# A change to a kernel

A Trainium2 kernel in raw Bass for eight cores. Each change is traced through the code before it is run; then its result is given, and at the end why.

## The inputs

From the reference program:

~~~python
kernel_name = 'mk_seq_postln_d1_jaxref_2048_c16edf'
def setup_inputs(seed: int = 0):
    np.random.seed(seed)
    _w = jnp.asarray
    def _L0_attn_setup():
        import jax, jax.numpy as jnp
        import numpy as np
        N_HEAD = 16
        N_KV_HEAD = 4
        WINDOW = 256
        ROPE_BASE = 10000.0
        def _rotate_half(x):
            h = x.shape[-1] // 2
            return jnp.concatenate([-x[..., h:], x[..., :h]], axis=-1)
        def _rope_cos_sin(T, D):
            inv_freq = 1.0 / ROPE_BASE ** (jnp.arange(0, D, 2, dtype=jnp.float32) / D)
            t = jnp.arange(T, dtype=jnp.float32)
            freqs = t[:, None] * inv_freq[None, :]
            emb = jnp.concatenate([freqs, freqs], axis=-1)
            return (jnp.cos(emb)[None, None], jnp.sin(emb)[None, None])
        def _masks(T, w):
            tq = jnp.arange(T)
            tk = jnp.arange(T)
            causal = tk[None, :] <= tq[:, None]
            i_blk = tq // w * w
            k_start = jnp.maximum(0, i_blk - w // 2)
            upper = tq - (i_blk - k_start)
            local = (tk[None, :] >= k_start[:, None]) & (tk[None, :] <= upper[:, None])
            return (causal, local)
        key = jax.random.key(seed)
        k0, k1, k2, k3, k4 = jax.random.split(key, 5)
        B, T, C = (1, 2048, 2048)
        D = C // N_HEAD
        s = 0.02
        return {'x': jax.random.normal(k0, (B, T, C), dtype=jnp.float32), 'wq': jax.random.normal(k1, (C, N_HEAD * D), dtype=jnp.float32) * s, 'wk': jax.random.normal(k2, (C, N_KV_HEAD * D), dtype=jnp.float32) * s, 'wv': jax.random.normal(k3, (C, N_KV_HEAD * D), dtype=jnp.float32) * s, 'wo': jax.random.normal(k4, (C, C), dtype=jnp.float32) * s}
    _L0_attn_in = _L0_attn_setup()
    def _L0_ffn_setup():
        import jax, jax.numpy as jnp
        import numpy as np
        LN_EPS = 1e-05
        L2_EPS = 1e-12
        def _l2norm(v, axis):
            n = jnp.sqrt(jnp.sum(v * v, axis=axis, keepdims=True))
            return v / jnp.maximum(n, L2_EPS)
        key = jax.random.key(seed)
        ks = jax.random.split(key, 4)
        B, N, D, E, S, H = (8, 2048, 2048, 16, 128, 512)
        x = jax.random.normal(ks[0], (B, N, D), dtype=jnp.float32)
        mu = jax.random.normal(ks[1], (D, E, S), dtype=jnp.float32) / np.sqrt(D)
        W1 = jax.random.normal(ks[2], (E, D, H), dtype=jnp.float32) * np.sqrt(2.0 / D)
        W2 = jax.random.normal(ks[3], (E, H, D), dtype=jnp.float32) * np.sqrt(2.0 / (H + D))
        return {'x': x, 'gamma': jnp.ones((D,), jnp.float32), 'beta': jnp.zeros((D,), jnp.float32), 'mu': mu, 'scale': jnp.ones((1,), jnp.float32), 'W1': W1, 'b1': jnp.zeros((E, H), jnp.float32), 'W2': W2, 'b2': jnp.zeros((E, D), jnp.float32)}
    _L0_ffn_in = _L0_ffn_setup()
    _d = {
        "L0_attn_x": _L0_attn_in["x"],
        "L0_attn_wq": _L0_attn_in["wq"],
        "L0_attn_wk": _L0_attn_in["wk"],
        "L0_attn_wv": _L0_attn_in["wv"],
        "L0_attn_wo": _L0_attn_in["wo"],
        "L0_ffn_gamma": _L0_ffn_in["gamma"],
        "L0_ffn_beta": _L0_ffn_in["beta"],
        "L0_ffn_mu": _L0_ffn_in["mu"],
        "L0_ffn_scale": _L0_ffn_in["scale"],
        "L0_ffn_W1": _L0_ffn_in["W1"],
        "L0_ffn_b1": _L0_ffn_in["b1"],
        "L0_ffn_W2": _L0_ffn_in["W2"],
        "L0_ffn_b2": _L0_ffn_in["b2"],
    }
    _x0 = _d["L0_attn_x"]
    _d["L0_attn_x"] = jax.random.normal(jax.random.fold_in(jax.random.key(seed), 1), (16, 2048, 2048), dtype=_x0.dtype)
    del _x0
    return _d
~~~

## The kernel

This version passes the check below. Parts that the changes do not touch are left out, as marked.

~~~python
import numpy as np
import ml_dtypes
import contextlib
import concourse.bass as bass
import concourse.mybir as mybir
from concourse.bass_utils import run_bass_kernel_spmd
F32 = mybir.dt.float32
BF16 = mybir.dt.bfloat16
F16 = mybir.dt.float16
U8 = mybir.dt.uint8
AF = mybir.ActivationFunctionType
ALU = mybir.AluOpType
AX = mybir.AxisListType
BF = ml_dtypes.bfloat16
T = 2048
C = 2048
NH = 16
NKV = 4
NE = 16
HH = 512
NCH = 16
NELEM = 2
# ... lines 23 to 25 left out
def host_constants():
# ... lines 27 to 36 left out
    return dict(
        cs=np.ascontiguousarray(np.stack([cos.astype(np.float16), sin.astype(np.float16)])),
        tri=np.ascontiguousarray(tri),
        ident=np.eye(128, dtype=BF),
# ... lines 41 to 51 left out
def window_items(i):
    G = i // 2
    outs = [("o", i - 1, nt, dg) for nt in range(2) for dg in range(4)] if i else []
# ... lines 55 to 74 left out
def attention_plan():
# ... lines 76 to 79 left out
    def tick():
# ... lines 81 to 83 left out
        for _, step in due:
# ... lines 85 to 157 left out
    def alone(items):
        for item in items:
            for _ in pieces(item):
# ... lines 161 to 178 left out
    alone([("o", 15, nt, dg) for nt in range(2) for dg in range(4)])
# ... lines 180 to 185 left out
    def new(self, name, n):
        if n <= self.value.get(name, 0):
            return False
        self.value[name] = n
        return True
def build_program():
# ... lines 192 to 194 left out
    IN, MID = "ExternalInput", "Internal"
    d_x = dram("x", [NELEM, T, C], F32, IN)
    d_xT = dram("xT_r", [NELEM * 4, 4, 128, 2048], F32, IN)
    d_qkv = dram("wqkv_r", [NSLAB, 128, 2048], F32, IN)
    d_wo = dram("wo", [C, C], F32, IN)
    d_mu = dram("mu_r", [NE, 128, 2048], F32, IN)
    d_w1 = dram("W1_r", [NE, 4, 128, 2048], F32, IN)
    d_w2 = dram("W2_r", [NE, 4, 128, 2048], F32, IN)
    d_b1 = dram("b1_r", [128, NE * 4], F32, IN)
    d_b2 = dram("b2", [NE, C], F32, IN)
    d_gam = dram("gamma", [1, C], F32, IN)
    d_bet = dram("beta", [1, C], F32, IN)
    d_scale = dram("scale", [1, 1], F32, IN)
    d_cs = dram("cs", [2, 128, T], F16, IN)
    d_tri = dram("tri", [128, 128], BF16, IN)
    d_id = dram("ident", [128, 128], BF16, IN)
    d_out = dram("out", [NELEM, T, C], F32, "ExternalOutput")
    d_x1 = dram("x1sp", [NELEM, T, C], F32, MID)
    d_xln = dram("xlnsp", [NELEM, T, C], BF16, MID)
    d_et = dram("etsp", [NCH, 128, 2048], BF16, MID)
    d_qkvc = dram("wqkv_c", [NSLAB, 128, 2048], BF16, MID)
    d_muc = dram("mu_c", [NE, 128, 2048], BF16, MID)
    d_w1c = dram("w1_c", [NE, 4, 128, 2048], BF16, MID)
    d_w2c = dram("w2_c", [NE, 4, 128, 2048], BF16, MID)
    st = contextlib.ExitStack()
    with st:
# ... lines 221 to 223 left out
        def v(off, dtype, cols):
            esz = {F32: 4, BF16: 2, F16: 2}[dtype]
            assert off % 4 == 0 and off + cols * esz <= TOTAL, (off, cols)
            return AR[:, off:off + cols * esz].bitcast(dtype)
        WO, XT, RING, RP, QB = 0, 65536, 81920, 94208, 102400
        KT, VA, OT, LOC = 120832, 137216, 153856, 170240
        Y, XL, GAM, EB, CONST = 174336, 190720, 194816, 203008, 218880
# ... lines 231 to 253 left out
        ident = v(CONST, BF16, 128)
# ... lines 255 to 262 left out
        rs = v(CONST + 1232, F32, 2)
        nb = v(CONST + 1240, F32, 1)
# ... lines 265 to 277 left out
        RE, RMU, RXL, MISC = 0, 65536, 131072, 196608
        Eg = v(RE, BF16, 32768).rearrange("p (g n c) -> p g n c", g=8, n=16)
        sout = [v(RE + e * 4096, BF16, 2048) for e in range(NE)]
        slab = [v(RMU + i * 4096, BF16, 2048) for i in range(16)]
        mu_pair = [v(RMU + i * 32768, BF16, 16384).rearrange("p (e c s) -> p e c s", e=8, c=16)
                   for i in range(2)]
        siT = [v(RMU + 40960 + i * 8192, BF16, 4096).rearrange("p (c s) -> p c s", c=16)
               for i in range(3)]
        rx = [v(RXL + n * 4096, BF16, 2048) for n in range(NCH)]
        xlnT = [v(212992, BF16, 2048), v(208896, BF16, 2048)]
        etst = v(204800, BF16, 2048)
        hv = [v(MISC + i * 1024, BF16, 512) for i in range(2)]
# ... lines 290 to 296 stand in the diff
        pr16 = [b.bitcast(BF16) for b in pr]
# ... lines 298 to 303 stand in the diff
        slabs = slab_order()
        slab_no = {x: k for k, x in enumerate(slabs)}
# ... lines 306 to 356 left out
        def e_free(i, h):
            H = i * 16 + h
            return 2 * H if h < 2 and i % 4 == 0 else 2 * (H - 1)
        def sl_count(el, j):
            return 16 * (el * (1 + len(range(j, 128, 10)) if j < 10 else el) + 1)
# ... lines 362 to 367 stand in the diff
                 "b_tx", "b_lg", "b_te", "b_dp", "b_ws", "b_th", "b_cb", "b_E", "b_et", "b_si", "b_h", "b_g",
# ... lines 369 to 375 stand in the diff
        S = {n: E(nc.semaphore(n)) for n in names}
        block = E(nc.Block())
        @block.tensor
        def _(e):
# ... lines 380 to 395 left out
            for p in plan:
                if p[0] in "kq":
                    _, G, s, x = p
# ... lines 399 to 402 left out
                    for c in range(4 * x, 4 * x + 4):
                        m = e.matmul(out=pr[b], lhsT=w[:, c * 128:(c + 1) * 128],
                                     rhs=xT[:, c * 512:(c + 1) * 512], start=c == 0, stop=c == NCH - 1)
                    if x == 3:
                        m.then_inc(S["pr"], 1)
                elif p[0] == "v":
                    _, G, kv, a = p
                    b = bank(p[:-1])
                    w = slab_in(G, "v", kv)
                    for c in range(NCH):
                        if c % 4 == 0 and new(f"D_xT{c // 4}", 16 * (G + 1)):
                            e.wait_ge(S[f"D_xT{c // 4}"], 16 * (G + 1))
                        m = e.matmul(out=pr[b][:, a * 128:(a + 1) * 128],
                                     lhsT=xT[:, c * 512 + a * 128:c * 512 + (a + 1) * 128],
                                     rhs=w[:, c * 128:(c + 1) * 128], start=c == 0, stop=c == NCH - 1)
                    if a == 3:
                        m.then_inc(S["pr"], 1)
                elif p[0] == "s":
                    _, i, h, ch = p
# ... lines 422 to 436 left out
                elif p[0] == "pv":
                    _, i, h, q = p
# ... lines 439 to 449 left out
                    for j in range(end + 1):
                        o = j * 256 + (128 if q and j <= 2 * w else 0)
                        m = e.matmul(out=ob[q][:, 0:129], lhsT=eb[:, o:o + 128], rhs=vaug[:, j, kv, 0:129],
                                     start=j == 0, stop=j == end)
                    if w > 0 and q == 0:
                        m = e.matmul(out=ob[q][:, 256:385], lhsT=lc[0], rhs=vaug[:, 2 * w - 1, kv, 0:129],
                                     start=True, stop=True)
                    elif w > 0:
                        o = (2 * w - 1) * 256 + 128
                        e.matmul(out=ob[q][:, 256:385], lhsT=eb[:, o:o + 128], rhs=vaug[:, 2 * w - 1, kv, 0:129],
                                 start=True, stop=False)
                        m = e.matmul(out=ob[q][:, 256:385], lhsT=lc[1], rhs=vaug[:, 2 * w, kv, 0:129],
                                     start=False, stop=True)
                    m.then_inc(S["pv"], 1)
                elif p[0] == "t":
                    _, i, pair = p
                    val = 2 * (i * 16 + pair * 2 + 1) + 2
# ... lines 467 to 469 left out
                    for x in range(4):
                        m = e.transpose(pr16[b][:, x * 128:(x + 1) * 128],
                                        osv[pair % 2][:, x * 128:(x + 1) * 128], ident)
                    m.then_inc(S["pr"], 1)
                elif p[0] == "o":
                    _, i, nt, dg, x = p
# ... lines 476 to 478 left out
                    for h in range(4 * x, 4 * x + 4):
                        if new("oT", i * 8 + h // 2 + 1):
                            e.wait_ge(S["oT"], i * 8 + h // 2 + 1)
                        m = e.matmul(out=pr[b], lhsT=oT[i % 2][:, nt, h, :],
                                     rhs=wo[h][:, dg * 512:(dg + 1) * 512], start=h == 0, stop=h == NH - 1)
                    if x == 3:
                        m.then_inc(S["pr"], 1)
                elif p[0] == "m" and p[2] < 2:
                    _, e_, hf = p
                    n = mu_no["m", e_]
                    b = bank(p[:-1])
                    if new("musq", 2 * n - 1 + hf):
                        e.wait_ge(S["musq"], 2 * n - 1 + hf)
                    for c in range(8):
                        m = e.matmul(out=pr[b][:, 0:128], lhsT=ones, rhs=musq[:, c * 128:(c + 1) * 128],
                                     start=hf == 0 and c == 0, stop=hf == 1 and c == 7)
                    m.then_inc(S["pr" if hf else "mu1"], 1)
            for el in range(NELEM):
                def turn_x(n, hf):
                    if new(f"D_rx{n}", 16 * (2 * el + 1)):
                        e.wait_ge(S[f"D_rx{n}"], 16 * (2 * el + 1))
                    if n > 0:
                        if new("b_xt", el * 32 + (n - 1) * 2 + hf + 1):
                            e.wait_ge(S["b_xt"], el * 32 + (n - 1) * 2 + hf + 1)
# ... lines 503 to 510 stand in the diff
                    m.then_inc(S["b_tx"], 1)
                def logits(n, pair):
# ... lines 513 to 515 left out
                    for j in range(pair * 8, pair * 8 + 8):
                        if new(f"D_sl{j}", sl_count(el, j)):
                            e.wait_ge(S[f"D_sl{j}"], sl_count(el, j))
                    if n > 0:
                        val = el * 32 + (n - 1) * 2 + pair + 1
                        if new("b_E", val):
# ... lines 522 to 527 stand in the diff
                                         lhsT=xlnT[n % 2][:, c * 128:(c + 1) * 128],
                                         rhs=mu_pair[pair][:, s * 4:s * 4 + 4, c, :],
                                         start=c == 0, stop=c == NCH - 1)
                    m.then_inc(S["b_lg"], 1)
                def turn_e(n, hf):
                    val = el * 32 + n * 2 + hf + 1
# ... lines 534 to 537 left out
                            e.wait_ge(S["b_et"], val - 2)
                    elif el == 0:
# ... lines 540 to 545 stand in the diff
                                        Eg[:, s // 2, n, (s % 2) * 128:(s % 2 + 1) * 128], ident)
                    m.then_inc(S["b_te"], 1)
                def disp(gp, cp):
                    b = cp % 2
                    n_ = el * 64 + gp * 8 + cp
                    val = el * 32 + (32 if gp > 3 else 31)
                    if new("b_E", val):
                        e.wait_ge(S["b_E"], val)
                    if gp == 0 and cp < 2:
                        if new("b_xt", el * 32 + 32):
                            e.wait_ge(S["b_xt"], el * 32 + 32)
                    elif new("b_si", n_ - 1):
                        e.wait_ge(S["b_si"], n_ - 1)
                    for s in range(2):
                        c = cp * 2 + s
                        for n in range(NCH):
                            m = e.matmul(out=ob[b][:, s * 256:(s + 1) * 256],
                                         lhsT=rx[n][:, c * 128:(c + 1) * 128], rhs=Eg[:, gp, n, :],
                                         start=n == 0, stop=n == NCH - 1)
                    m.then_inc(S["b_dp"], 1)
                def w1(e_):
# ... lines 567 to 592 stand in the diff
                        e.wait_ge(S["b_g"], el * 16 + e_ + 1)
                    if e_ == 0 and new("b_et", el * 32 + 32):
                        e.wait_ge(S["b_et"], el * 32 + 32)
# ... lines 596 to 602 stand in the diff
                            if e_ > 0 and new("b_so", (el * 16 + e_ - 1) * 4 + dg + 1):
                                e.wait_ge(S["b_so"], (el * 16 + e_ - 1) * 4 + dg + 1)
                            m = e.matmul(out=so[dg], lhsT=hT[e_ % 2][:, c * 128:(c + 1) * 128],
                                         rhs=slab[k % 10][:, dg * 512:(dg + 1) * 512], start=c == 0, stop=c == 3)
                        m.then_inc(S["b_ws"], 1)
                turn_x(0, 0)
                turn_x(0, 1)
                for n in range(NCH):
                    if n + 1 < NCH:
                        turn_x(n + 1, 0)
                    logits(n, 0)
                    if n + 1 < NCH:
# ... lines 615 to 619 left out
                        turn_e(n - 1, 1)
                for cp in range(8):
# ... lines 622 to 654 stand in the diff
                        m.then_inc(S["b_cb"], 1)
        @block.scalar
        def _(e):
            new = Passed().new
            e.wait_ge(S["const"], 1)
            for p in plan:
                if p[0] in "kq" and p[-1] == 3:
# ... lines 662 to 667 left out
                    e.activation(out=qraw[(r - 1) % 2], in_=pr[(n - 1) % 2], func=AF.Copy).then_inc(S["qraw"], 1)
                elif p[0] == "v" and p[-1] == 3:
                    _, G, kv, _a = p
# ... lines 671 to 675 left out
                    e.activation(out=vaug[:, g * 4:g * 4 + 4, kv, 0:128],
                                 in_=pr[(n - 1) % 2].rearrange("p (t d) -> p t d", t=4),
                                 func=AF.Copy).then_inc(S["vst"], 1)
                elif p[0] == "s":
                    _, i, h, ch = p
# ... lines 681 to 691 left out
                elif p[0] == "t":
                    _, i, pair = p
# ... lines 694 to 698 left out
                    e.activation(out=oT[i % 2][:, :, pair * 2:pair * 2 + 2, :],
                                 in_=pr16[(n - 1) % 2][:, 0:512].rearrange("p (a h d) -> p a h d", a=2, h=2),
                                 func=AF.Copy).then_inc(S["oT"], 1)
                elif p[0] == "ln2":
                    _, i, nt = p
                    el, n, L = i // 8, (i % 8) * 2 + nt, ln_no[i, nt]
                    e.wait_ge(S["nb"], L)
                    e.activation(out=yv[nt], in_=yv[nt], func=AF.Identity, bias=nb,
                                 scale=rs[:, 0:1]).then_inc(S["yn"], 1)
                    e.wait_ge(S["yn"], L)
                    e.dma_start(out=d_x1[el, n * 128:(n + 1) * 128, :], in_=yv[nt]).then_inc(S[f"D_x1st{nt}"], 16)
# ... lines 710 to 715 left out
            for el in range(NELEM):
                def expo(n, pair):
                    val = el * 32 + n * 2 + pair + 1
# ... lines 719 to 722 left out
                    if el and new("b_cb", el * 64):
                        e.wait_ge(S["b_cb"], el * 64)
                    e.activation(out=Eg[:, pair * 4:pair * 4 + 4, n, :],
                                 in_=sc[pair].rearrange("p (g c) -> p g c", g=4), func=AF.Exp,
                                 bias=negS, scale=rn[el][:, n:n + 1],
                                 accum_out=rsp[:, n, pair:pair + 1]).then_inc(S["b_E"], 1)
                def evict_e(n, hf):
# ... lines 730 to 735 stand in the diff
                        if new("b_cs", el * 32 + n * 2):
                            e.wait_ge(S["b_cs"], el * 32 + n * 2)
                    e.activation(out=etst[:, hf * 1024:(hf + 1) * 1024], in_=pr16[hf],
                                 func=AF.Copy).then_inc(S["b_et"], 1)
                def evict_d(gp, cp):
                    n = el * 64 + gp * 8 + cp + 1
                    if new("b_dp", n):
                        e.wait_ge(S["b_dp"], n)
                    if gp < 3 and new("b_lg", el * 32 + 32):
                        e.wait_ge(S["b_lg"], el * 32 + 32)
                    if gp > 2 and new("b_ws", el * 128 + (2 * (gp - 3) + 1) * 8 + 4):
                        e.wait_ge(S["b_ws"], el * 128 + (2 * (gp - 3) + 1) * 8 + 4)
                    e.activation(out=siT[gp % 3][:, cp * 2:cp * 2 + 2, :],
# ... lines 749 to 782 stand in the diff
                        evict_e(n - 1, 0)
                    expo(n, 1)
                    if n:
                        evict_e(n - 1, 1)
                for cp in range(8):
# ... lines 788 to 808 stand in the diff
            nd = 0
            e.memset(mhalf, -0.5)
# ... lines 811 to 818 left out
            def ln_stats(L, s6):
                nonlocal nd
                if new("yn", L - 1):
                    e.wait_ge(S["yn"], L - 1)
# ... lines 823 to 835 left out
            def ln_bias(L):
                e.wait_ge(S["pow"], L)
                e.tensor_scalar(out=nb, in0=mv[:, 0:1], scalar1=rs[:, 0:1], scalar2=-1.0,
                                op0=ALU.mult, op1=ALU.mult).then_inc(S["nb"], 1)
# ... lines 840 to 856 left out
            for p in plan:
                if p[0] in "kq" and p[-1] == 3:
                    kind, G, s, _ = p
# ... lines 860 to 881 left out
                elif p[0] == "pv":
                    _, i, h, q = p
                    H, w, pair, r = i * 16 + h, i % 8, h // 2, rec[q]
                    blk = osv[pair % 2][:, (q * 2 + h % 2) * 128:(q * 2 + h % 2 + 1) * 128]
                    P = i * 8 + pair
                    e.wait_ge(S["pv"], 2 * H + q + 1)
                    free = pr_no["t", (P - 2) // 8, (P - 2) % 8] if P >= 2 else 0
                    if w == 0:
                        e.reciprocal(out=r[:, 0:1], in_=ob[q][:, 128:129]).then_inc(S["dv"], 1)
# ... lines 891 to 894 left out
                        e.tensor_scalar(out=blk, in0=ob[q][:, 0:128], scalar1=r[:, 0:1], scalar2=2.0,
                                        op0=ALU.mult, op1=ALU.mult).then_inc(S["os"], 1)
                    else:
                        e.reciprocal(out=r, in_=ob[q][:, 128:385:256]).then_inc(S["dv"], 1)
                        nd += 1
                        e.wait_ge(S["dv"], nd)
                        e.tensor_scalar(out=gpv[q], in0=ob[q][:, 0:128], scalar1=r[:, 0:1], scalar2=None,
# ... lines 902 to 906 left out
                        e.scalar_tensor_tensor(out=blk, in0=ob[q][:, 256:384], scalar=r[:, 1:2], in1=gpv[q],
                                               op0=ALU.mult, op1=ALU.add).then_inc(S["os"], 1)
                elif p[0] == "o" and p[-1] == 3:
                    _, i, nt, dg, _x = p
                    n, R = pr_no[p[:-1]], res_no[p[:-1]]
                    y = yv[nt][:, dg * 512:(dg + 1) * 512]
                    if new("pr", n):
                        e.wait_ge(S["pr"], n)
                    if new(f"D_y{nt}", 16 * (i + 1)):
                        e.wait_ge(S[f"D_y{nt}"], 16 * (i + 1))
                    e.tensor_tensor(out=y, in0=pr[(n - 1) % 2], in1=y, op=ALU.add).then_inc(S["res"], 1)
                    e.wait_ge(S["res"], R)
                    e.bn_stats(out=st6[:, dg * 6:(dg + 1) * 6], in_=y).then_inc(S["dv"], 1)
# ... lines 920 to 924 left out
                elif p[0] == "ln3":
                    _, i, nt = p
                    el, n, L = i // 8, (i % 8) * 2 + nt, ln_no[i, nt]
                    e.wait_ge(S["yn"], L)
# ... lines 929 to 932 left out
                    e.scalar_tensor_tensor(out=xlv, in0=yv[nt], scalar=rs[:, 1:2], in1=gamv, op0=ALU.mult,
# ... lines 934 to 943 left out
                elif p[0] == "m":
                    _, e_, hf = p
                    n = mu_no["m", e_]
                    if hf < 2:
                        if new("D_muld", 16 * n):
                            e.wait_ge(S["D_muld"], 16 * n)
                        if hf:
# ... lines 951 to 953 left out
                        x = mus[:, hf * 1024:(hf + 1) * 1024]
# ... lines 955 to 966 left out
                                        op=ALU.mult).then_inc(S["mus"], 1)
                elif p[0] == "end":
# ... lines 969 to 975 stand in the diff
                    if n > 1:
                        if new("b_lg", el * 32 + (n - 2) * 2 + 2):
                            e.wait_ge(S["b_lg"], el * 32 + (n - 2) * 2 + 2)
# ... lines 979 to 988 stand in the diff
                    val = el * 32 + n * 2 + hf + 1
                    if new("b_et", val):
                        e.wait_ge(S["b_et"], val)
# ... lines 992 to 999 stand in the diff
                        copy_x(n + 1, 1)
# ... lines 1001 to 1003 left out
                sum_e(NCH - 1, 0)
                sum_e(NCH - 1, 1)
# ... lines 1006 to 1015 left out
                nd += 1
# ... lines 1017 to 1023 stand in the diff
                    for dg in range(4):
                        e.tensor_tensor(out=sout[e_][:, dg * 512:(dg + 1) * 512], in0=so[dg],
                                        in1=b2v[e_ % 2][:, dg * 512:(dg + 1) * 512],
                                        op=ALU.add).then_inc(S["b_so"], 1)
                e.wait_ge(S["b_rsi"], el + 1)
                L0 = N_LN + el * 16
                for n in range(NCH):
# ... lines 1031 to 1041 stand in the diff
                        e.bn_stats(out=s6[:, dg * 6:(dg + 1) * 6], in_=y).then_inc(S["dv"], 1)
                        nd += 1
                        if n and dg == 0:
                            ln_stats(L0 + n, (st6, st6b)[(n - 1) % 2])
# ... lines 1046 to 1051 stand in the diff
            new = Passed().new
            e.wait_ge(S["const"], 1)
# ... lines 1054 to 1071 left out
            for p in plan:
# ... lines 1073 to 1085 left out
                elif p[0] == "s" and p[3] == chunks(p[1] % 8) - 1:
                    _, i, h, ch = p
# ... lines 1088 to 1103 left out
                elif p[0] == "ln1":
                    L = ln_no[p[1:]]
                    e.wait_ge(S["stat"], L)
                    e.tensor_tensor(out=rs, in0=pw, in1=mhalf, op=ALU.pow).then_inc(S["pow"], 1)
# ... lines 1108 to 1122 left out
                elif p[0] == "m" and p[2] == 2 and p[1] + 1 < NE and p[1] != 3:
# ... lines 1124 to 1129 left out
            for L in range(N_LN + 1, N_LN + 33):
                e.wait_ge(S["stat"], L)
                e.tensor_tensor(out=rs, in0=pw, in1=mhalf, op=ALU.pow).then_inc(S["pow"], 1)
        @block.sync
        def _(e):
            new = Passed().new
            e.dma_start(out=ident, in_=d_id).then_inc(S["D_const"], 16)
# ... lines 1137 to 1163 left out
            def load_y(i, nt):
                el, n = i // 8, (i % 8) * 2 + nt
                e.dma_start(out=yv[nt], in_=d_x[el, n * 128:(n + 1) * 128, :]).then_inc(S[f"D_y{nt}"], 16)
            def load_mu_slab(el, j):
                e.dma_start(out=slab[j], in_=d_muc[j]).then_inc(S[f"D_sl{j}"], 16)
            def load_xln(el, n):
                e.dma_start(out=rx[n], in_=d_xln[el, n * 128:(n + 1) * 128, :]).then_inc(S[f"D_rx{n}"], 16)
            for p in plan:
# ... lines 1172 to 1181 left out
                elif p[0] == "ln3":
                    _, i, nt = p
                    el, n, L = i // 8, (i % 8) * 2 + nt, ln_no[i, nt]
                    e.wait_ge(S["xg"], L)
                    if i < 15:
                        e.wait_ge(S[f"D_x1st{nt}"], 16 * (i + 1))
# ... lines 1188 to 1193 left out
                elif p[0] == "end":
# ... lines 1195 to 1197 left out
                    for j in range(9):
                        load_mu_slab(0, j)
                    e.wait_ge(S["pv"], 512)
                    for j in range(9, 16):
                        load_mu_slab(0, j)
                    e.wait_ge(S["D_xlst"], 16 * 16)
                    for n in range(5):
                        load_xln(0, n)
# ... lines 1206 to 1209 left out
            for nt in range(2):
                e.wait_ge(S[f"D_x1st{nt}"], 256)
            for n in range(5, NCH):
                load_xln(0, n)
            for el in range(NELEM):
                def store_et(n):
                    e.wait_ge(S["b_et"], el * 32 + n * 2 + 2)
                    e.dma_start(out=d_et[n], in_=etst).then_inc(S["D_etst"], 16)
# ... lines 1218 to 1224 stand in the diff
                            e.wait_ge(S["b_lg"], el * 32 + 32)
                        if new("D_pre", 512):
                            e.wait_ge(S["D_pre"], 512)
                    elif new("b_ws", el * 128 + k - 9):
                        e.wait_ge(S["b_ws"], el * 128 + k - 9)
                    e.dma_start(out=slab[k % 10], in_=src).then_inc(S[f"D_sl{k % 10}"], 16)
# ... lines 1231 to 1273 stand in the diff
def _stage_weights(inputs):
    def f32(name):
# ... lines 1276 to 1280 left out
    w1 = f32("L0_ffn_W1").reshape(NE, 4, 4, 128, HH).transpose(0, 1, 3, 2, 4)
    w = dict(
        wqkv_r=np.ascontiguousarray(qkv),
        wo=np.ascontiguousarray(f32("L0_attn_wo")),
        mu_r=np.ascontiguousarray(cols(f32("L0_ffn_mu").reshape(C, NE * 128), NE)),
        W1_r=np.ascontiguousarray(w1.reshape(NE, 4, 128, 2048)),
        W2_r=np.ascontiguousarray(f32("L0_ffn_W2").reshape(NE, 4, 128, 2048)),
        b1_r=np.ascontiguousarray(f32("L0_ffn_b1").reshape(NE * 4, 128).T),
# ... lines 1289 to 1291 left out
        scale=np.ascontiguousarray(f32("L0_ffn_scale").reshape(1, 1)),
# ... lines 1293 to 1309 left out
~~~

## The check

Each version is built for the chip and then run in the instruction-level simulator with its race detector on. The run must end, and the outputs must be finite and agree with the reference within bounds. A version can fail by a data race, a semaphore race, a deadlock, NaN or inf, wrong values, a read of memory that it has not written, or a refusal by the build. The simulator fills memory that was never written with NaN and refuses most reads of bytes that still belong to an earlier tile. The race detector takes semaphore waits and drains, with what follows from them, as order. Queue order serves between TensorE's matmuls and transposes, except in the row-tile case below; on another engine it does not order a compute instruction's write after an earlier compute instruction's read, whatever the distance. It also counts as data races, when nothing orders them, two engines on one PSUM bank and 32-partition quadrant, reads included; two matmuls from different row tiles of one tiling mode into one bank and quadrant; and two Pool instructions in which different Q7 cores both read or both write the same 16 partitions, the cores being counted from each operand's start partition. A wait on an engine's compute instruction covers its earlier compute instructions. Most reads of SBUF or PSUM bytes last written under another tensor's name are refused, padding included.

## Change 1, to the kernel above

~~~diff
--- before.py
+++ after.py
@@ -290,7 +290,8 @@
         hT = [v(MISC + 2048 + i * 1024, BF16, 512) for i in range(2)]
         b2v = [v(MISC + 4096 + i * 8192, F32, 2048) for i in range(2)]
         csp = v(217088, F32, 256).rearrange("p (n s) -> p n s", s=16)
-        y2 = [v(MISC + i * 8192, F32, 2048) for i in range(2)]
+        y2 = [v(o, F32, 2048) for o in (RMU + 40960, RMU + 57344, RMU + 49152, RMU + 32768,
+                                        MISC + 8192, MISC)]
         sc = [E(nc.psum_tensor(f"sc{i}", [128, 1024], F32)).ap() for i in range(2)]
         ob = [E(nc.psum_tensor(f"ob{i}", [128, 512], F32)).ap() for i in range(2)]
         pr = [E(nc.psum_tensor(f"pr{i}", [128, 512], F32)).ap() for i in range(2)]
@@ -298,6 +299,8 @@
         ob16 = [b.bitcast(BF16) for b in ob]
         hp = sc[0][:, 0:512]
         hpT = sc[0][:, 512:1024].bitcast(BF16)
+        hp_of = [hp] * 15 + [ob[0]]
+        hpT_of = [hpT] * 15 + [ob16[1]]
         so = [sc[1][:, 0:512], sc[1][:, 512:1024], pr[0], pr[1]]
         grp = [[sc[0][:, 0:512], sc[0][:, 512:1024], ob[0], ob[1]], so]
         plan = attention_plan()
@@ -362,6 +365,13 @@
         def w_count(el, k):
             j = k % 10
             return 16 * (el * (1 + len(range(j, 128, 10))) + 1 + k // 10 + 1)
+        def w_no(e_, s):
+            return e_ * 8 + s if e_ < 14 else 112 + (e_ - 14) * 4 + s + (4 if s > 3 else 0)
+        w_slabs = sorted((w_no(e_, s), e_, s) for e_ in range(NE) for s in range(8))
+        def row_buf(n):
+            return n % 4 if n < 14 else n - 10
+        def row_count(el, n):
+            return 16 * (el * (4, 4, 3, 3, 1, 1)[row_buf(n)] + (n // 4 if n < 14 else 0) + 1)
         names = ["const", "sc", "pv", "pr", "mu1", "exp", "qraw", "vst", "oT", "musqrt", "yn",
                  "rt", "rope", "os", "res", "stat", "nb", "xg", "xl", "mv2", "musq", "mus", "dv",
                  "mask", "pow", "rnp", "rn",
@@ -369,7 +379,8 @@
                  "b_xt", "b_cs", "b_csi", "b_rsi", "b_so", "b_cy",
                  "D_const", "D_gb", "D_wo", "D_cs", "D_xlst", "D_pre", "D_muld", "D_must", "D_etst"]
         names += [f"D_xT{x}" for x in range(4)] + [f"D_y{x}" for x in range(2)]
-        names += [f"D_x1st{x}" for x in range(2)] + [f"D_b2{x}" for x in range(2)] + [f"D_out{x}" for x in range(2)]
+        names += [f"D_x1st{x}" for x in range(2)] + [f"D_b2{x}" for x in range(2)]
+        names += [f"D_row{x}" for x in range(6)] + [f"D_out{x}" for x in range(6)]
         names += [f"D_ringc{x}" for x in range(NRING)] + [f"D_ring{x}" for x in range(NRING)]
         names += [f"D_cst{x}" for x in range(NRING)]
         names += [f"D_sl{x}" for x in range(16)] + [f"D_rx{x}" for x in range(16)]
@@ -503,8 +514,8 @@
                     elif el == 0:
                         if new("os", 512):
                             e.wait_ge(S["os"], 512)
-                    elif new("b_cy", el * 64):
-                        e.wait_ge(S["b_cy"], el * 64)
+                    elif new("b_cy", el * 64 - 4):
+                        e.wait_ge(S["b_cy"], el * 64 - 4)
                     for c in range(8):
                         o = (hf * 8 + c) * 128
                         m = e.transpose(ob16[hf][:, c * 128:(c + 1) * 128], rx[n][:, o:o + 128], ident)
@@ -522,6 +533,8 @@
                             e.wait_ge(S["b_E"], val)
                     elif el == 0 and new("exp", N_S):
                         e.wait_ge(S["exp"], N_S)
+                    elif el and new("b_cy", el * 64 - 4 + 2 * pair):
+                        e.wait_ge(S["b_cy"], el * 64 - 4 + 2 * pair)
                     for c in range(NCH):
                         for s in range(2):
                             m = e.matmul(out=sc[pair][:, s * 512:(s + 1) * 512],
@@ -540,6 +553,8 @@
                         name, last = pr_freed(N_PR + 1 + hf)
                         if new(name, last):
                             e.wait_ge(S[name], last)
+                    elif new("b_cy", el * 64):
+                        e.wait_ge(S["b_cy"], el * 64)
                     for k in range(8):
                         s = hf * 8 + k
                         m = e.transpose(pr16[hf][:, k * 128:(k + 1) * 128],
@@ -567,26 +582,25 @@
                     gp, x = e_ // 2, e_ % 2
                     if new("b_si", el * 64 + gp * 8 + 8):
                         e.wait_ge(S["b_si"], el * 64 + gp * 8 + 8)
-                    if e_ > 0:
-                        if new("b_h", el * 16 + e_):
-                            e.wait_ge(S["b_h"], el * 16 + e_)
+                    if 0 < e_ < 15 and new("b_h", el * 16 + e_):
+                        e.wait_ge(S["b_h"], el * 16 + e_)
                     for q in range(4):
-                        k = e_ * 8 + q
+                        k = w_no(e_, q)
                         if new(f"D_sl{k % 10}", w_count(el, k)):
                             e.wait_ge(S[f"D_sl{k % 10}"], w_count(el, k))
                         for a in range(4):
                             c = q * 4 + a
-                            m = e.matmul(out=hp, lhsT=siT[gp % 3][:, c, x * 128:(x + 1) * 128],
+                            m = e.matmul(out=hp_of[e_], lhsT=siT[gp % 3][:, c, x * 128:(x + 1) * 128],
                                          rhs=slab[k % 10][:, a * 512:(a + 1) * 512],
                                          start=c == 0, stop=c == NCH - 1)
                         m.then_inc(S["b_ws"], 1)
                 def turn_h(e_):
                     if new("b_h", el * 16 + e_ + 1):
                         e.wait_ge(S["b_h"], el * 16 + e_ + 1)
-                    if e_ > 0 and new("b_g", el * 16 + e_):
+                    if 0 < e_ < 15 and new("b_g", el * 16 + e_):
                         e.wait_ge(S["b_g"], el * 16 + e_)
                     for c in range(4):
-                        m = e.transpose(hpT[:, c * 128:(c + 1) * 128], hv[e_ % 2][:, c * 128:(c + 1) * 128], ident)
+                        m = e.transpose(hpT_of[e_][:, c * 128:(c + 1) * 128], hv[e_ % 2][:, c * 128:(c + 1) * 128], ident)
                     m.then_inc(S["b_th"], 1)
                 def w2(e_):
                     if new("b_g", el * 16 + e_ + 1):
@@ -596,7 +610,7 @@
                     if e_ == 0 and new("b_E", el * 32 + 32):
                         e.wait_ge(S["b_E"], el * 32 + 32)
                     for c in range(4):
-                        k = e_ * 8 + 4 + c
+                        k = w_no(e_, 4 + c)
                         if new(f"D_sl{k % 10}", w_count(el, k)):
                             e.wait_ge(S[f"D_sl{k % 10}"], w_count(el, k))
                         for dg in range(4):
@@ -622,33 +636,33 @@
                     disp(0, cp)
                     if cp < 2:
                         turn_e(NCH - 1, cp)
-                for e_ in range(NE):
+                for e_ in range(14):
                     nxt = e_ // 2 + 1
                     cp = e_ % 2 * 4
                     w1(e_)
-                    if nxt < 8:
-                        disp(nxt, cp)
+                    disp(nxt, cp)
                     turn_h(e_)
-                    if nxt < 8:
-                        disp(nxt, cp + 1)
+                    disp(nxt, cp + 1)
+                    disp(nxt, cp + 2)
+                    disp(nxt, cp + 3)
                     w2(e_)
-                    if nxt < 8:
-                        disp(nxt, cp + 2)
-                        disp(nxt, cp + 3)
+                w1(14)
+                w1(15)
+                turn_h(14)
+                turn_h(15)
+                w2(14)
+                w2(15)
                 for n in range(NCH):
                     for dg in range(4):
                         if new(f"D_rx{n}", 16 * (2 * el + 2)):
                             e.wait_ge(S[f"D_rx{n}"], 16 * (2 * el + 2))
-                        if new("b_so", el * 64 + 64):
-                            e.wait_ge(S["b_so"], el * 64 + 64)
-                        if n == 0:
-                            if new("b_g", el * 16 + 16):
-                                e.wait_ge(S["b_g"], el * 16 + 16)
-                            if new("b_si", el * 64 + 64):
-                                e.wait_ge(S["b_si"], el * 64 + 64)
-                        elif n > 1 and new("b_cy", el * 64 + (n - 2) * 4 + dg + 1):
+                        if n > 1 and new("b_cy", el * 64 + (n - 2) * 4 + dg + 1):
                             e.wait_ge(S["b_cy"], el * 64 + (n - 2) * 4 + dg + 1)
                         for s in range(NE):
+                            if n == 1 and new("b_so", el * 64 + 61 + dg):
+                                e.wait_ge(S["b_so"], el * 64 + 61 + dg)
+                            if new("b_so", el * 64 + s * 4 + dg + 1):
+                                e.wait_ge(S["b_so"], el * 64 + s * 4 + dg + 1)
                             m = e.matmul(out=grp[n % 2][dg], lhsT=rx[n][:, s * 128:(s + 1) * 128],
                                          rhs=sout[s][:, dg * 512:(dg + 1) * 512],
                                          start=s == 0, stop=s == NE - 1)
@@ -730,6 +744,8 @@
                     val = el * 32 + n * 2 + hf + 1
                     if new("b_te", val):
                         e.wait_ge(S["b_te"], val)
+                    if n == 0 and el and new("D_out4", row_count(0, 14)):
+                        e.wait_ge(S["D_out4"], row_count(0, 14))
                     if n > 0:
                         if new("D_etst", 16 * (el * 16 + n)):
                             e.wait_ge(S["D_etst"], 16 * (el * 16 + n))
@@ -749,34 +765,33 @@
                                  in_=ob[cp % 2].rearrange("p (c s) -> p c s", c=2),
                                  func=AF.Copy).then_inc(S["b_si"], 1)
                 def evict_h(e_):
-                    if new("b_ws", el * 128 + e_ * 8 + 4):
-                        e.wait_ge(S["b_ws"], el * 128 + e_ * 8 + 4)
+                    if new("b_ws", el * 128 + w_no(e_, 3) + 1):
+                        e.wait_ge(S["b_ws"], el * 128 + w_no(e_, 3) + 1)
                     if new("b_csi", el + 1):
                         e.wait_ge(S["b_csi"], el + 1)
                     if e_ >= 2 and new("b_th", el * 16 + e_ - 1):
                         e.wait_ge(S["b_th"], el * 16 + e_ - 1)
-                    e.activation(out=hv[e_ % 2], in_=hp, func=AF.Copy,
+                    if el and new("D_out5", row_count(0, 15)):
+                        e.wait_ge(S["D_out5"], row_count(0, 15))
+                    e.activation(out=hv[e_ % 2], in_=hp_of[e_], func=AF.Copy,
                                  scale=csi[:, e_:e_ + 1]).then_inc(S["b_h"], 1)
                 def gelu(e_):
                     if new("b_th", el * 16 + e_ + 1):
                         e.wait_ge(S["b_th"], el * 16 + e_ + 1)
-                    if e_ >= 2 and new("b_ws", el * 128 + (e_ - 1) * 8):
-                        e.wait_ge(S["b_ws"], el * 128 + (e_ - 1) * 8)
+                    if e_ >= 2 and new("b_ws", el * 128 + w_no(e_ - 2, 7) + 1):
+                        e.wait_ge(S["b_ws"], el * 128 + w_no(e_ - 2, 7) + 1)
                     for c in range(4):
                         m = e.activation(out=hT[e_ % 2][:, c * 128:(c + 1) * 128],
-                                         in_=hpT[:, c * 128:(c + 1) * 128], func=AF.Gelu,
+                                         in_=hpT_of[e_][:, c * 128:(c + 1) * 128], func=AF.Gelu,
                                          bias=b1v[:, e_ * 4 + c:e_ * 4 + c + 1])
                     m.then_inc(S["b_g"], 1)
                 def norm(n):
                     L = N_LN + el * 16 + n + 1
                     e.wait_ge(S["nb"], L)
-                    e.activation(out=y2[n % 2], in_=y2[n % 2], func=AF.Identity, bias=nb,
-                                 scale=rs[:, 0:1]).then_inc(S["yn"], 1)
+                    y = y2[row_buf(n)]
+                    e.activation(out=y, in_=y, func=AF.Identity, bias=nb, scale=rs[:, 0:1]).then_inc(S["yn"], 1)
                     e.wait_ge(S["yn"], L)
-                    e.dma_start(out=d_out[el, n * 128:(n + 1) * 128, :], in_=y2[n % 2]).then_inc(S[f"D_out{n % 2}"], 16)
-                if el:
-                    for x in range(2):
-                        e.wait_ge(S[f"D_out{x}"], 128 * el)
+                    e.dma_start(out=d_out[el, n * 128:(n + 1) * 128, :], in_=y).then_inc(S[f"D_out{row_buf(n)}"], 16)
                 for n in range(NCH):
                     expo(n, 0)
                     if n:
@@ -788,21 +803,23 @@
                     evict_d(0, cp)
                     if cp < 2:
                         evict_e(NCH - 1, cp)
-                for e_ in range(NE):
+                for e_ in range(14):
                     nxt = e_ // 2 + 1
                     cp = e_ % 2 * 4
                     evict_h(e_)
-                    if nxt < 8:
-                        evict_d(nxt, cp)
+                    evict_d(nxt, cp)
                     gelu(e_)
-                    if nxt < 8:
-                        evict_d(nxt, cp + 1)
-                        evict_d(nxt, cp + 2)
-                        evict_d(nxt, cp + 3)
+                    evict_d(nxt, cp + 1)
+                    evict_d(nxt, cp + 2)
+                    evict_d(nxt, cp + 3)
+                evict_h(14)
+                evict_h(15)
+                gelu(14)
+                gelu(15)
                 for n in range(NCH):
                     norm(n)
-            for x in range(2):
-                e.wait_ge(S[f"D_out{x}"], 128 * NELEM)
+            for n in range(10, NCH):
+                e.wait_ge(S[f"D_out{row_buf(n)}"], row_count(1, n))
         @block.vector
         def _(e):
             new = Passed().new
@@ -969,7 +986,7 @@
                     token_norms(0)
             token_norms(1)
             for el in range(NELEM):
-                def copy_x(n, hf):
+                def copy_x(n, hf, el=el):
                     val = el * 32 + n * 2 + hf + 1
                     if new("b_tx", val):
                         e.wait_ge(S["b_tx"], val)
@@ -979,10 +996,8 @@
                     elif el == 0:
                         if new("mask", 256):
                             e.wait_ge(S["mask"], 256)
-                    else:
-                        for x in range(2):
-                            if new(f"D_out{x}", 128 * el):
-                                e.wait_ge(S[f"D_out{x}"], 128 * el)
+                    elif n == 1 and new("D_out4", row_count(0, 14)):
+                        e.wait_ge(S["D_out4"], row_count(0, 14))
                     e.tensor_copy(out=xlnT[n % 2][:, hf * 1024:(hf + 1) * 1024],
                                   in_=ob16[hf]).then_inc(S["b_xt"], 1)
                 def sum_e(n, hf):
@@ -992,8 +1007,9 @@
                     e.tensor_reduce(out=csp[:, n, hf * 8:hf * 8 + 8],
                                     in_=etst[:, hf * 1024:(hf + 1) * 1024].rearrange("p (s q) -> p s q", s=8),
                                     axis=AX.X, op=ALU.add).then_inc(S["b_cs"], 1)
-                copy_x(0, 0)
-                copy_x(0, 1)
+                if el == 0:
+                    copy_x(0, 0)
+                    copy_x(0, 1)
                 for n in range(NCH):
                     if n + 1 < NCH:
                         copy_x(n + 1, 0)
@@ -1017,7 +1033,7 @@
                 e.wait_ge(S["dv"], nd)
                 e.reciprocal(out=rsi, in_=rtmp).then_inc(S["b_rsi"], 1)
                 for e_ in range(NE):
-                    val = el * 128 + e_ * 8 + 8
+                    val = el * 128 + w_no(e_, 7) + 1
                     if new("b_ws", val):
                         e.wait_ge(S["b_ws"], val)
                     e.wait_ge(S[f"D_b2{e_ % 2}"], 16 * (el * 8 + e_ // 2 + 1))
@@ -1031,11 +1047,11 @@
                     s6 = (st6, st6b)[n % 2]
                     for dg in range(4):
                         val = el * 64 + n * 4 + dg + 1
-                        y = y2[n % 2][:, dg * 512:(dg + 1) * 512]
+                        y = y2[row_buf(n)][:, dg * 512:(dg + 1) * 512]
                         if new("b_cb", val):
                             e.wait_ge(S["b_cb"], val)
                         if dg == 0:
-                            e.wait_ge(S[f"D_y{n % 2}"], 256 + 16 * (el * 8 + n // 2 + 1))
+                            e.wait_ge(S[f"D_row{row_buf(n)}"], row_count(el, n))
                         e.scalar_tensor_tensor(out=y, in0=grp[n % 2][dg], scalar=rsi[:, n:n + 1], in1=y,
                                                op0=ALU.mult, op1=ALU.add).then_inc(S["b_cy"], 1)
                         e.wait_ge(S["b_cy"], val)
@@ -1046,6 +1062,9 @@
                         if n and dg == 1:
                             ln_bias(L0 + n)
                 ln_stats(L0 + NCH, st6b)
+                if el == 0:
+                    copy_x(0, 0, 1)
+                    copy_x(0, 1, 1)
                 ln_bias(L0 + NCH)
         @block.gpsimd
         def _(e):
@@ -1218,7 +1237,7 @@
                 for n in range(NCH - 1):
                     store_et(n)
                 def load_w(k):
-                    e_, s = k // 8, k % 8
+                    _, e_, s = w_slabs[k]
                     src = d_w1c[e_, s] if s < 4 else d_w2c[e_, s - 4]
                     if k < 10:
                         if new("b_lg", el * 32 + 32):
@@ -1231,43 +1250,63 @@
                 def load_b2(e_):
                     e.dma_start(out=b2v[e_ % 2],
                                 in_=d_b2[e_:e_ + 1, :].partition_broadcast(128)).then_inc(S[f"D_b2{e_ % 2}"], 16)
+                def load_et(n):
+                    e.dma_start(out=rx[n], in_=d_et[n]).then_inc(S[f"D_rx{n}"], 16)
+                def load_row(n):
+                    e.dma_start(out=y2[row_buf(n)],
+                                in_=d_x1[el, n * 128:(n + 1) * 128, :]).then_inc(S[f"D_row{row_buf(n)}"], 16)
                 for k in range(10):
                     load_w(k)
                 store_et(NCH - 1)
                 e.wait_ge(S["D_etst"], 256 * (el + 1))
                 e.wait_ge(S["b_cs"], el * 32 + 32)
+                if el:
+                    e.wait_ge(S["D_out4"], row_count(0, 14))
+                    e.wait_ge(S["D_out5"], row_count(0, 15))
                 load_b2(0)
                 load_b2(1)
                 for e_ in range(NE):
-                    for s in range(8):
-                        k = e_ * 8 + s + 10
-                        if e_ == 13 and s == 4:
+                    for k in range(e_ * 8 + 10, min(e_ * 8 + 18, 128)):
+                        load_w(k)
+                        if k == 118:
                             e.wait_ge(S["b_dp"], el * 64 + 64)
-                            for n in range(NCH):
-                                e.dma_start(out=rx[n], in_=d_et[n]).then_inc(S[f"D_rx{n}"], 16)
-                        if k < 128:
-                            load_w(k)
+                            load_et(0)
+                            load_row(0)
                     if e_ + 2 < NE:
                         e.wait_ge(S["b_so"], (el * 16 + e_) * 4 + 4)
                         load_b2(e_ + 2)
-                e.wait_ge(S["b_ws"], el * 128 + 128)
-                if el == 0:
-                    for j in range(16):
+                load_et(1)
+                load_row(1)
+                load_et(2)
+                if new("b_ws", el * 128 + w_no(15, 3) + 1):
+                    e.wait_ge(S["b_ws"], el * 128 + w_no(15, 3) + 1)
+                load_row(2)
+                load_et(3)
+                if new("b_ws", el * 128 + 128):
+                    e.wait_ge(S["b_ws"], el * 128 + 128)
+                load_row(3)
+                for n in range(NCH):
+                    if n + 4 < NCH:
+                        load_et(n + 4)
+                    if el == 0 and n < 8:
+                        load_mu_slab(1, n)
+                    if n == 8:
+                        e.wait_ge(S["b_so"], el * 64 + 64)
+                        load_row(14)
+                        load_row(15)
+                    if el == 0:
+                        e.wait_ge(S["b_cb"], n * 4 + 4)
+                        load_xln(1, n)
+                    if n < 10 or el == 0 and n < 14:
+                        e.wait_ge(S[f"D_out{row_buf(n)}"], row_count(el, n))
+                    if n < 10:
+                        load_row(n + 4)
+                    elif el == 0 and n < 14:
+                        j = {10: 12, 11: 8, 12: 10, 13: 14}[n]
                         load_mu_slab(1, j)
-                e.wait_ge(S["b_so"], el * 64 + 64)
-                for n in range(NCH + 1):
-                    if n >= 1 and el == 0:
-                        e.wait_ge(S["b_cb"], n * 4)
-                        load_xln(1, n - 1)
-                    if n == 0:
-                        for m in range(2):
-                            e.dma_start(out=y2[m], in_=d_x1[el, m * 128:(m + 1) * 128, :]).then_inc(S[f"D_y{m}"], 16)
-                    elif n >= 1 and n + 1 < NCH:
-                        m = n + 1
-                        e.wait_ge(S[f"D_out{m % 2}"], 16 * (el * 8 + (m - 2) // 2 + 1))
-                        e.dma_start(out=y2[m % 2], in_=d_x1[el, m * 128:(m + 1) * 128, :]).then_inc(S[f"D_y{m % 2}"], 16)
-            for x in range(2):
-                e.wait_ge(S[f"D_out{x}"], 128 * NELEM)
+                        load_mu_slab(1, j + 1)
+            for n in range(10, NCH):
+                e.wait_ge(S[f"D_out{row_buf(n)}"], row_count(1, n))
             for x in range(4):
                 e.wait_ge(S[f"D_xT{x}"], 128)
     return nc
~~~

### Trace

1. Hunks in order.
- `y2`: two buffers become six: 0, 1, 2 over siT[0], siT[2], siT[1]; 3 over slabs 8 and 9; 4 at 204800; 5 at 196608.
- `hp_of`, `hpT_of`: expert 15 uses ob[0] and ob16[1].
- `w_no`, `w_slabs`, `row_buf`, `row_count`: new slab order and counts.
- Names: six `D_row`, six `D_out`.
- PE: `turn_x`, `logits`, `turn_e` get split `b_cy` waits at el=1; w1, turn_h, w2 and the expert loop are reordered; the combine waits on `b_so` per slice.
- ScalarE: `D_out4` and `D_out5` waits replace the block wait; gelu, evict_h and norm are re-indexed.
- VectorE: `copy_x` takes `el`, and el=1's first two copies move into el=0's tail; row buffers change.
- Sync: weights in the new order, `load_et` and `load_row` spread out, mu slabs reloaded per buffer.

2. Does `w_no` match PE issue order? For e_<14 it is 0..111. w1(14) is 112..115, w1(15) is 112+4+s = 116..119, w2(14) is 112+s+4 = 120..123, w2(15) is 124..127. PE issues w1(14), w1(15), turn_h(14), turn_h(15), w2(14), w2(15). `b_ws` rises in the same order. `load_w(k)` for k≥10 waits for k-9, which is completion of number k-10 in the same slab. VectorE waits `w_no(e_,7)+1`: 124 for expert 14, 128 for 15. These agree.

3. Can the expert loop jam? Trip e_=0: PE does w1(0), disp(1,0), turn_h(0), disp(1,1), (1,2), (1,3), w2(0). ScalarE does evict_h(0), evict_d(1,0), gelu(0), then three evictions. disp(1,3) has n_=11 and needs `b_si` 10, which is evict_d(1,1), placed after gelu(0); gelu needs `b_th` 1, from turn_h(0), which PE has issued already. Trip 13 with gp=7 has the same shape. In the tail, evict_h(15) needs `b_ws` 120, ahead of turn_h(14) on PE; no cycle. On sync, k=118 waits `b_ws` 109, the first slab of w2(13), whose weights 108..111 are already loaded; `b_dp` 64 precedes that on PE. `load_b2(15)` waits for expert 13's `b_so`, which w2(13) feeds.

4. PSUM for expert 15. w1(15) writes ob[0] with no `b_h` wait. ob[0] last held disp(7,6); w1(14) waited `b_si` 64, so both ob banks were evicted. turn_h(15) writes ob16[1], covered likewise, after `b_h` 16. Meanwhile evict_h(14) reads sc[0]'s first bank and gelu(14) its second: separate banks. turn_h(14) waits `b_g` 14 before rewriting hpT. hv[1] for evict_h(15) waits `b_th` 14; hT[1] for gelu(15) waits `b_ws` 112. Both are exact.

5. The combine loses `b_g` 16, `b_si` 64 and `b_so` 64. Is grp[0] free at n=0? hp: turn_h(14) waited `b_h` 15. hpT: w2(14) waited `b_g` 15. ob[0]: turn_h(15) waited `b_h` 16. ob[1]: w2(15) waited `b_g` 16. sout[s] slice dg is gated by `s * 4 + dg + 1`, the exact VectorE count. grp[1] at n=1 is so[dg]; its last reads are counts 61+dg, waited for. VectorE may read so while PE fills grp[0], in other banks.

6. Row buffers against old tenants, el=0.
- Row 0 over siT[0]: last gp 6, experts 12 and 13; w1(13) ends at 108 and sync has passed 109.
- Row 1 over siT[2]: gp 5, experts 10 and 11, earlier still.
- Row 2 over siT[1]: gp 7; sync waits `w_no(15, 3) + 1` = 120.
- Row 3 over slabs 8 and 9: last k=118, 119; sync waits 128.
- Rows 14 and 15 over b2v, hv, hT, etst, xlnT[1]: sync has `b_so` 64, `b_ws` 128, `D_etst` and `b_cs`.
xlnT[0] begins at 212992, where row 4 ends.

7. Counts. Buffer 0 takes rows 0, 4, 8, 12; buffer 1 takes 1, 5, 9, 13; buffers 2 and 3 three each; 4 and 5 one each. This matches `(4, 4, 3, 3, 1, 1)`. Row 4 is loaded only after `D_out0` 16. At el=1 row 0 gives 16*(4+0+1)=80, after el=0's 64. The last, row 12, gives 128. Each `D_row` or `D_out` has one DMA in flight, as the next load waits for the previous store; the Trainium skill's warning on two DMAs sharing a semaphore is respected.

8. Mu slabs for el=1. Slabs 0..7 load after `b_ws` 128. Row 10 is buffer 2 (offset 49152, slabs 12 and 13): table gives 12. Row 11, buffer 3: 8. Row 12, buffer 0 (40960): 10. Row 13, buffer 1 (57344): 14. All follow the matching `D_out`. `load_xln(1, n)` waits `b_cb` n*4+4, so group n has finished reading rx[n].

9. el=1 start on PSUM. turn_x(0,·) writes ob, last used by n=14; `b_cy` 60 covers it. logits pair 0 writes sc[0], also n=14: 60. Pair 1 writes sc[1], n=15 slices 0 and 1: 62. turn_e(0) writes pr, slices 2 and 3: 64. Exact in each case.

10. Early `copy_x(0, hf, 1)`. It waits `b_tx` 33 or 34, which needs `D_rx0` 48 and `b_cy` 60, both reachable before `ln_bias`; norm(15) waits later, so there is no loop. Its write to xlnT[0] follows VectorE's own b2v[1] reads: VectorE waited on its later `b_cy`, which covers those. PE's el=0 logits are covered through `b_cb`. `copy_x(1, ·)` touches row 4 bytes and waits `D_out4` 16.

11. ScalarE at el=1. etst lies in row 4: evict_e at n=0 waits `D_out4`. hv and hT lie in row 5: evict_h waits `D_out5` before either is written. Eg is guarded by `b_cb` 64. Sync waits both before `load_b2(0)`. The old D_etst store of etst is ordered through row 14's load, issued after sync's `D_etst` 256. d_et rewritten at el=1 follows PE's `D_rx` waits through `b_cb`. The second `D_out4` increment comes after all three waits on the first.

12. Lines computing csi and rsi are left out but unchanged; ScalarE's `nb` waits order el=0 reads before el=1 writes. Operands keep legal memories: ScalarE reads ob in PSUM, DMA touches only SBUF and DRAM.

13. No fault stands. The riskiest access is the early `copy_x` and turn_x overlapping el=0's last row, closed by `elif new("b_cy", el * 64 - 4)`. The forecast is a pass, with residual doubt in omitted lines.

Verdict before the run: it passes the check (chance of passing: 86 in 100).

### Result

The version passed the check. It also gave the right result on a Trainium2 chip.

## Why change 1 passed

A near version deadlocked:

~~~text
DeadlockException: Deadlock detected!
simulate(): machine quiescent with 5 timeline(s) still parked — deadlock:
  Core 0: PE waits for ACT, ACT waits for PE.
  Core 0: PE is stuck at I-21486 (EventSemaphore, just before kernel.py:600): b_h (Sem137) is 15 and must be >= 16. ACT I-31190 (Activation, kernel.py:773) would add 1, but comes 1 instruction after I-31189, where ACT is stuck; 16 more instructions would add to it.
  Core 0: ACT is stuck at I-31189 (EventSemaphore, just before kernel.py:773): b_ws (Sem131) is 120 and must be >= 124. PE I-21500 (Matmult, kernel.py:616) would add 1, but comes 14 instructions after I-21486, where PE is stuck; 135 more instructions would add to it.
[cut]
~~~

From that version to this one (the hunks that bear on the fault; 6 others are left out):

~~~diff
--- before.py
+++ after.py
@@ -366,4 +366,7 @@
             j = k % 10
             return 16 * (el * (1 + len(range(j, 128, 10))) + 1 + k // 10 + 1)
+        def w_no(e_, s):
+            return e_ * 8 + s if e_ < 14 else 112 + (e_ - 14) * 4 + s + (4 if s > 3 else 0)
+        w_slabs = sorted((w_no(e_, s), e_, s) for e_ in range(NE) for s in range(8))
         def row_buf(n):
             return n % 4 if n < 14 else n - 10
@@ -763,6 +766,6 @@
                                  func=AF.Copy).then_inc(S["b_si"], 1)
                 def evict_h(e_):
-                    if new("b_ws", el * 128 + e_ * 8 + 4):
-                        e.wait_ge(S["b_ws"], el * 128 + e_ * 8 + 4)
+                    if new("b_ws", el * 128 + w_no(e_, 3) + 1):
+                        e.wait_ge(S["b_ws"], el * 128 + w_no(e_, 3) + 1)
                     if new("b_csi", el + 1):
                         e.wait_ge(S["b_csi"], el + 1)
~~~

The change makes PE issue w1(14), w1(15), turn_h(14), turn_h(15), w2(14), w2(15), so `b_ws` no longer rises in `e_ * 8 + s` order for the last two experts. When w1(15) ends, PE has added 112 + 4 + 4 = 120. `evict_h` keeps step through `w_no(e_, 3) + 1`: w_no(15, 3) is 112 + 4 + 3 = 119, so it waits for 120, reached before turn_h(15).

The near version waited for `e_ * 8 + 4`, which is 124 for expert 15. Its message shows exactly that: ACT holds at `b_ws` 120 of 124, and PE holds in turn_h(15) at `b_h` 15 of 16. The next PE increment, I-21500, belongs to w2(14), 14 instructions behind PE's stop. Each needs the other first. The added `w_no` and its use in `evict_h` remove that cycle.

The deciding rule comes from the code and the message: a counted wait must use the producer's issue order, and no count may depend on work queued behind a wait for an increment that the waiter makes only after its own wait for that count. The kernel before the change finished each expert before the next, so `e_ * 8 + 4` was exact there. The full version also gave the right result on the chip.

The trace in hindsight. Steps 2 and 3 decided it: `w_no` matches PE's order, and "evict_h(15) needs `b_ws` 120, ahead of turn_h(14) on PE; no cycle". The near run confirms that this wait carries the risk. Step 9's "Exact in each case" is too strong: the last reads of sc[0] and ob[0] in n=14 are counts 58 and 59, and that of pr[0] in n=15 is 63, so those waits are safe but later than they need to be. Step 12 has two false details. The first: "Lines computing csi and rsi are left out"; `e.reciprocal(out=rsi, in_=rtmp)` is printed, and only what fills rtmp, and csi's computation, are not. The second: "ScalarE's `nb` waits order el=0 reads before el=1 writes" has the direction wrong for csi, because an `nb` wait holds ScalarE for VectorE; what holds a later VectorE write behind ScalarE's el=0 reads is VectorE's own waits, the `yn` wait in `ln_stats` among them. That step therefore rests partly on left-out lines, and the result settles its doubt for this check. The counts in the other steps recount correctly: 109 for k=118, 80 and 128 for buffer 0, and 60, 62, 64 for the split `b_cy` waits.

To carry over. When a change reorders the instructions that raise a counting semaphore, recompute every wait threshold from the new issue order, and check that the awaited increment does not sit behind a wait on output that the waiter makes only after its own wait.
